# A change to a kernel

A Trainium2 kernel in raw Bass. Each change is traced through the code before it is run; then its result is given, and at the end why.

## The inputs

From the reference program:

~~~python
kernel_name = 'mk_adj_ffn_d1_adj_r2_10da6a'
_drawn_inputs = setup_inputs
def setup_inputs(seed: int=0):
    np.random.seed(seed)
    _w = jnp.asarray
    def _rec_inputs():
        import jax
        import jax.numpy as jnp
        _gk = jax.random.key(seed)
        x = -0.0002928 + 1 * jax.random.normal(jax.random.fold_in(_gk, 1), (128, 64, 128), jnp.float32)
        _a = jax.random.bernoulli(jax.random.fold_in(_gk, 2), 0.125, (64, 64))
        _a = jnp.logical_or(_a, jnp.swapaxes(_a, -1, -2))
        _a = jnp.logical_or(_a, jnp.eye(64, dtype=bool))
        adj = _a.astype(jnp.int32)
        return (x, adj)
    x, adj = _rec_inputs()
    def _L0_gnn_setup():
        import jax, jax.numpy as jnp
        import numpy as np
        ALPHA = 0.2
        key = jax.random.key(seed)
        k1, k2, k3, k4 = jax.random.split(key, 4)
        B, N, Din, Dout = (8, 1024, 128, 128)
        h = jax.random.normal(k1, (B, N, Din), dtype=jnp.float32)
        adj = jax.random.randint(k2, (N, N), 0, 2, dtype=jnp.int32)
        w_bound = float(np.sqrt(6.0 / (Din + Dout)))
        a_bound = float(np.sqrt(6.0 / (2 * Dout + 1)))
        W = jax.random.uniform(k3, (Din, Dout), dtype=jnp.float32, minval=-w_bound, maxval=w_bound)
        a = jax.random.uniform(k4, (2 * Dout, 1), dtype=jnp.float32, minval=-a_bound, maxval=a_bound)
        return {'h': h, 'adj': adj, 'W': W, 'a': a}
    _L0_gnn_all = _L0_gnn_setup()
    _L0_gnn_in = {k: v for k, v in _L0_gnn_all.items() if k in ('W', 'a')}
    del _L0_gnn_all
    def _L0_ffn_setup():
        import jax, jax.numpy as jnp
        import numpy as np
        B, S, D, H, E, K = (8, 4096, 128, 512, 8, 2)
        key = jax.random.key(seed)
        ks = jax.random.split(key, 7)
        s_in = 1.0 / np.sqrt(D)
        s_hid = 1.0 / np.sqrt(H)
        return {'x': jax.random.normal(ks[0], (B, S, D), dtype=jnp.float32), 'Wg': jax.random.uniform(ks[1], (E, D), jnp.float32, -s_in, s_in), 'bg': jax.random.uniform(ks[2], (E,), jnp.float32, -s_in, s_in), 'W1': jax.random.uniform(ks[3], (E, H, D), jnp.float32, -s_in, s_in), 'b1': jax.random.uniform(ks[4], (E, H), jnp.float32, -s_in, s_in), 'W2': jax.random.uniform(ks[5], (E, D, H), jnp.float32, -s_hid, s_hid), 'b2': jax.random.uniform(ks[6], (E, D), jnp.float32, -s_hid, s_hid)}
    _L0_ffn_all = _L0_ffn_setup()
    _L0_ffn_in = {k: v for k, v in _L0_ffn_all.items() if k in ('Wg', 'bg', 'W1', 'b1', 'W2', 'b2')}
    del _L0_ffn_all
    return {'x': x, 'adj': adj, 'L0_gnn_W': _L0_gnn_in['W'], 'L0_gnn_a': _L0_gnn_in['a'], 'L0_ffn_Wg': _L0_ffn_in['Wg'], 'L0_ffn_bg': _L0_ffn_in['bg'], 'L0_ffn_W1': _L0_ffn_in['W1'], 'L0_ffn_b1': _L0_ffn_in['b1'], 'L0_ffn_W2': _L0_ffn_in['W2'], 'L0_ffn_b2': _L0_ffn_in['b2']}
def setup_inputs(seed=0):
    import zlib
    import numpy as np
    out = dict(_drawn_inputs(seed))
    spreads = {}
    factors = {'L0_ffn_b1': 4.006, 'L0_ffn_b2': 3.186}
    for name, (base, spread) in spreads.items():
        noise = np.random.default_rng([zlib.crc32(name.encode()), seed]).standard_normal(out[name].shape)
        drawn = base * np.exp(spread * noise) if base else spread * noise
        out[name] = jnp.asarray(drawn.astype(out[name].dtype))
    for name, factor in factors.items():
        out[name] = (out[name] * factor).astype(out[name].dtype)
    return out
~~~

## The kernel

This version passes the check below. Parts that the changes do not touch are left out, as marked.

~~~python
import concourse.bass as bass
from concourse import mybir
from contextlib import ExitStack
F32 = mybir.dt.float32
F32R = mybir.dt.float32r
BF16 = mybir.dt.bfloat16
I32 = mybir.dt.int32
U32 = mybir.dt.uint32
ALU = mybir.AluOpType
ACT = mybir.ActivationFunctionType
AX = mybir.AxisListType.X
P = 128
NODES = 64
TOKENS = 128 * NODES
D = 128
H = 512
E = 8
SUB = 4
GROUP = SUB * P
GROUPS = TOKENS // GROUP
HC = H // P
WEIGHT, ID = D, D + 1
ROW = D + 2
# ... lines 24 to 26 left out
AHEAD = 4
BATCHES = [slice(0, 1), slice(1, AHEAD)]
BATCH = AHEAD - 1
# ... lines 30 to 44 stand in the diff
LOADS = 4
LEAD = 2
# ... lines 47 to 50 left out
C_EXPERT = C_BEFORE + P
# ... lines 52 to 70 stand in the diff
    with ctx:
        def sb(name, shape, dt=F32):
            return ctx.enter_context(nc.sbuf_tensor(name, shape, dt))
# ... lines 74 to 83 stand in the diff
        ident_b = sb("ident_b", [P, P], BF16)
# ... lines 85 to 102 left out
        w1_raw = sb("w1_raw", [P, E, H])
        w2_raw = sb("w2_raw", [P, E, HC, D])
        w1_hi = sb("w1_hi", [P, E, H], F32R)
        w1_lo = sb("w1_lo", [P, E, H], F32R)
        w2_hi = sb("w2_hi", [P, E, HC, D], F32R)
        w2_lo = sb("w2_lo", [P, E, HC, D], F32R)
        pad_rows = sb("pad_rows", [P, 2, SUB, ROW])
        x_all = sb("x_all", [P, GROUPS, SUB, D])
# ... lines 111 to 139 left out
        rows = [sb(f"rows{q}", [P, 2, SUB, ROW]) for q in range(2)]
# ... lines 141 to 144 left out
        gap = sb("gap", [P, SUB])
# ... lines 146 to 159 stand in the diff
        blocks_i = sb("blocks_i", [P, E], I32)
        blocks_r = sb("blocks_r", [P, E])
        blocks_m = sb("blocks_m", [P, E])
# ... lines 163 to 172 stand in the diff
        xl = sb("xl", [P, GROUP], F32R)
        meta = sb("meta", [P, META, SUB, 2])
        hr = [v[:, :, :].rearrange("p s d -> p (s d)") for v in (z, score, prob, prob_t)]
        hh = sb("hh", [P, HC, GROUP], F32R)
        hl = sb("hl", [P, HC, GROUP], F32R)
# ... lines 178 to 187 stand in the diff
        ps_gate_late = ps_setup[:, 128:128 + SUB * E]
        ps_x, ps_yt, ps_y = bank[0], bank[5], bank[6]
        ps_h = bank[1:5]
# ... lines 191 to 203 left out
        row_zeros = sem("row_zeros")
# ... lines 205 to 210 left out
        pads_ok = sem("pads_ok")
# ... lines 212 to 254 left out
        gap_ok = sem("gap_ok")
# ... lines 256 to 262 stand in the diff
        chosenb_ok = sem("chosenb_ok")
        rowid_ok = sem("rowid_ok")
        rowx_ok = sem("rowx_ok")
        rowp_ok = sem("rowp_ok")
        rank_ps = sem("rank_ps")
# ... lines 268 to 281 stand in the diff
        pairs_ok = sem("pairs_ok")
        pads_out = sem("pads_out")
        beyond_out = sem("beyond_out")
        xs_in = sem("xs_in")
        xs_ps = sem("xs_ps")
        xh_ok = sem("xh_ok")
        xl_ok = sem("xl_ok")
# ... lines 289 to 295 left out
        yb_ok = sem("yb_ok")
# ... lines 297 to 319 stand in the diff
            for t in range(end):
                at(t)
        def block_bound(eng, e):
            return eng.value_load(until_i[0:1, e:e + 1], min_val=SURE_BLOCKS + 1, max_val=MOST_BLOCKS)
# ... lines 324 to 334 stand in the diff
            eng.dma_start(xs[:, :, :], slots[bass.ds(first_row, GROUP), :].rearrange("(p s) r -> p s r", s=SUB)
                          ).then_inc(xs_in, 16)
        def sure_row(i):
            return i // 2 * CAP + i % 2 * GROUP
# ... lines 339 to 342 left out
        def _(sp):
            sp.dma_start(a_sb[:, :], a).then_inc(c_a, 16)
            sp.dma_start(cst[:, :], consts).then_inc(c_cst, 16)
            sp.dma_start(x_all[:, 0, :, :], x_groups[0]).then_inc(x_in[0], 16)
            sp.dma_start(wt_sb[:, :], wt).then_inc(c_wt, 16)
            sp.wait_ge(int_zeros, 1)
            sp.dma_start(adj_i[0:NODES, 0:NODES], adj).then_inc(c_adj0, 16)
            sp.dma_start(adj_i[NODES:P, NODES:P], adj).then_inc(c_adj1, 16)
            sp.dma_start(w_sb[:, :], w).then_inc(c_w, 16)
            sp.dma_start(x_all[:, 1, :, :], x_groups[1]).then_inc(x_in[1], 16)
            sp.dma_start(wg_sb[:, :], wg_t).then_inc(c_wg, 16)
            sp.dma_start(bg_sb[:, :], bg.partition_broadcast(P)).then_inc(c_bg, 16)
            for g in range(2, LOADS):
                sp.dma_start(x_all[:, g, :, :], x_groups[g]).then_inc(x_in[g], 16)
            with sp.Fori(1, GROUPS // LOADS) as m:
                for n in range(LOADS):
                    sp.wait_ge(x_in[n], 16 * m)
                    sp.dma_start(x_all[:, bass.ds(LOADS * m + n, 1), :, :],
                                 x_groups[bass.ds(LOADS * m + n, 1)].rearrange("g p s d -> p g s d")).then_inc(x_in[n], 16)
            sp.dma_start(w1_raw[:, :, :], w1_t).then_inc(c_w1, 16)
# ... lines 363 to 368 stand in the diff
                                         (SUB * g + SUB, 16 * 2 * SUB * m, 32 * g)]
                sp.wait_ge(xn2_ok, xn2_due)
                if later(m):
                    sp.wait_ge(rows_out[q], sent)
                if later(g):
# ... lines 374 to 379 stand in the diff
                for q in range(2):
# ... lines 381 to 386 left out
            sp.wait_ge(table_ok, 1)
            bounds = [SURE_BLOCKS]
# ... lines 389 to 391 left out
            for k in range(LEAD):
                sp.dma_start(slots[bass.ds(n + ((E - 1) * CAP + (k + 1) * GROUP), GROUP), :].rearrange("(p s) r -> p s r", s=SUB),
                             pad_rows[:, (E - 1) % 2, :, :]).then_inc(beyond_out, 16)
            for e in range(E - 1):
                bounds.append(block_bound(sp, e))
                sp.wait_ge(pads_out, 16 * max(e + 1, 2))
                with sp.Fori(bounds[e], bounds[e + 1]) as i:
                    row = nc.s_assert_within((i - bounds[e]) * GROUP + rest_row(e), rest_row(e), (e + 1) * CAP - GROUP,
                                             skip_runtime_bounds_check_because="an expert has at most TOKENS tokens")
                    load_block(sp, row, i)
            bounds.append(block_bound(sp, E - 1))
# ... lines 403 to 434 stand in the diff
                if gr is not None:
                    pool.wait_ge(slot_ok, gr + 1)
                    pool.wait_ge(rowx_ok, 32 * (gr + 1))
                    pool.sem_inc(stood, 1)
                    for k in range(2):
                        for j in range(SUB):
                            nc.gpsimd.indirect_dma_start(
                                out=slots, out_offset=bass.IndirectOffsetOnAxis(
# ... lines 443 to 483 stand in the diff
            act.wait_ge(c_cst, 16)
            nc.scalar.copy(act_scratch[:, :], cst[:, 0:1]).then_inc(yb_ok, FIRST)
            def high_halves(e):
# ... lines 487 to 490 left out
                nc.scalar.copy(w2_hi[:, bass.ds(e, 1), :, :].rearrange("p e c d -> p (e c d)"),
                               w2_raw[:, bass.ds(e, 1), :, :].rearrange("p e c d -> p (e c d)")).then_inc(hi_ok, 1)
# ... lines 493 to 535 left out
            def second_norm(gx, q):
# ... lines 537 to 539 left out
                for j in range(SUB):
                    nc.scalar.activation(xn2[q][:, j, :], x_all[:, bass.ds(gx, 1), j, :].rearrange("p g d -> p (g d)"), ACT.Identity, bias=shift[:, j:j + 1],
                                         scale=rstds[:, bass.ds(gx, 1), 0, j]).then_inc(xn2_ok, 1)
# ... lines 543 to 632 left out
            def pad(e):
                n = act.value_load(count_i[0:1, e:e + 1], min_val=0, max_val=TOKENS)
                act.dma_start(slots[bass.ds(n + e * CAP, GROUP), :].rearrange("(p s) r -> p s r", s=SUB),
                              pad_rows[:, e % 2, :, :]).then_inc(pads_out, 16)
            by_steps(act, step, GROUPS)
            drain()
            for i in range(2, SURE_BLOCKS):
# ... lines 640 to 645 left out
                if i == 3:
                    act.wait_ge(pads_ok, 2)
                    act.wait_ge(table_ok, 1)
# ... lines 649 to 651 left out
            bounds = [SURE_BLOCKS]
            for e in range(E):
# ... lines 654 to 656 left out
                with act.Fori(bounds[e], bounds[e + 1]) as i:
# ... lines 658 to 660 left out
                    if e == E - 1:
                        act.wait_ge(beyond_out, 16 * LEAD)
                        row = nc.s_assert_within((i - bounds[e]) * GROUP + (e * CAP + LEAD * GROUP), e * CAP + LEAD * GROUP,
                                                 (e + 1) * CAP + (LEAD - 1) * GROUP,
# ... lines 665 to 674 stand in the diff
            nc.vector.memset(sure[:, 0:SURE], 2.0)
# ... lines 676 to 681 stand in the diff
            nc.vector.memset(count_f[:, 0, :], 0.0).then_inc(start_ok, 1)
# ... lines 683 to 692 stand in the diff
            last.then_inc(a_rep_ok, 1)
# ... lines 694 to 698 left out
            def first_stats(b):
# ... lines 700 to 710 left out
                nc.vector.tensor_scalar(var1[:, BATCHES[b], :], mv1[:, BATCHES[b], :, 1], EPS, None, ALU.add).then_inc(var1_ok, 1)
            def first_rstd(b):
                n = BATCHES[b].stop - BATCHES[b].start
                dve.wait_ge(root1_ok, b + 1)
                nc.vector.tensor_tensor(square[:, 0:n, :], root[:, 0:n, :], root[:, 0:n, :], ALU.mult).then_inc(square1_ok, 1)
# ... lines 716 to 721 left out
            def add_counts(gr):
# ... lines 723 to 725 left out
                nc.vector.tensor_tensor(rank[:, :, :], ps_rank.rearrange("p (t e) -> p t e", t=SUB),
                                        base[:, :, :], ALU.add).then_inc(rank_ok, 1)
# ... lines 728 to 743 left out
            def write_slots(gr, q, m):
# ... lines 745 to 747 left out
                with nc.allow_low_precision(reason="one term of a sum is a slot's number, the others are zero"):
                    nc.vector.tensor_reduce(slot_i[q][:, :], slot_p[:, :, :, :].rearrange("p k t e -> p (k t) e"),
                                            AX, ALU.add).then_inc(slot_ok, 1)
# ... lines 751 to 755 left out
            def residual(gx):
                dve.wait_ge(u_ok, gx + 1)
                nc.vector.scalar_tensor_tensor(x_all[:, bass.ds(gx, 1), :, :].rearrange("p g s d -> p (g s) d"),
                                               u[:, :, :], -1.0,
                                               x_all[:, bass.ds(gx, 1), :, :].rearrange("p g s d -> p (g s) d"),
                                               ALU.add, ALU.add).then_inc(x2_ok, 1)
            def second_stats(gx):
                dve.wait_ge(x2_ok, gx + 1)
                dve.sem_inc(met, 1)
# ... lines 765 to 775 stand in the diff
                for j in range(SUB):
# ... lines 777 to 789 left out
            def choose(gl):
# ... lines 791 to 794 left out
                nc.vector.tensor_tensor(logit[:, :, :], gate.rearrange("p (t e) -> p t e", t=SUB),
                                        bg_sb[:, None, :].to_broadcast([P, SUB, E]), ALU.add).then_inc(logit_ok, 1)
                dve.wait_ge(logit_ok, gl + 1)
                dve.sem_inc(met, 1)
# ... lines 799 to 802 left out
                nc.vector.tensor_tensor(gap[:, :], top[:, :, 1], top[:, :, 0], ALU.subtract).then_inc(gap_ok, 1)
# ... lines 804 to 807 left out
                nc.vector.tensor_copy(top_f[:, :, :], top_i[:, :, 0:2].rearrange("p t k -> p k t")).then_inc(topf_ok, 1)
                dve.wait_ge(topf_ok, gl + 1)
# ... lines 810 to 818 stand in the diff
                    dve.wait_ge(rank_ps, gl)
                nc.vector.tensor_tensor(chosen_b[:, :, :], chosen[:, 0, :, :], chosen[:, 1, :, :], ALU.add
                                        ).then_inc(chosenb_ok, 1)
            def newton_1(gx):
                dve.wait_ge(root2_ok, gx + 1)
                n = norms(gx)
                nc.vector.tensor_tensor(square2[:, 0:n, :], root2[:, 0:n, :], root2[:, 0:n, :], ALU.mult).then_inc(square2_ok, 1)
# ... lines 826 to 830 left out
            def newton_3(gx):
# ... lines 832 to 835 left out
                nc.vector.scalar_tensor_tensor(rstds[:, bass.ds(gx, 1), 0:n, :].rearrange("p g k s -> p (g k) s"), square2[:, 0:n, :],
                                               1.5, root2[:, 0:n, :], ALU.add, ALU.mult).then_inc(rstd2_ok, 1)
# ... lines 838 to 842 left out
            def gap_sum(gl):
                dve.wait_ge(gape_ok, gl + 1)
                nc.vector.tensor_scalar(gap_1[:, :], gap_e[:, :], 1.0, None, ALU.add).then_inc(gap1_ok, 1)
            def first_weight(gl, q, m):
# ... lines 847 to 849 left out
                nc.vector.reciprocal(rows[1 - q][:, 0, :, WEIGHT], gap_1[:, :]).then_inc(p1_ok, 1)
            def second_weight(gl, q):
                dve.wait_ge(p1_ok, gl + 1)
# ... lines 853 to 864 stand in the diff
                    first_stats(0)
                if gr is not None:
# ... lines 867 to 869 left out
                if gx is not None and norms(gx) > 1:
                    of = gx + AHEAD
                    dve.wait_ge(x_in[of % LOADS], 16 * (of // LOADS + 1))
# ... lines 873 to 880 left out
                if g1 is not None:
                    dve.wait_ge(score_ok, g1 + 1)
                    nc.vector.tensor_reduce(neg_max[:, :], score[:, :, :], AX, ALU.max, negate=True).then_inc(neg_ok, 1)
# ... lines 884 to 886 left out
                if g0 is not None:
# ... lines 888 to 896 left out
                    if later(g0):
                        dve.wait_ge(xn1_ps, g0)
                    for j in range(SUB):
                        nc.vector.tensor_scalar(xn1[:, j, :], x_all[:, bass.ds(g0, 1), j, :].rearrange("p g d -> p (g d)"),
# ... lines 901 to 908 stand in the diff
                    choose(gl)
                if g1 is not None:
                    dve.wait_ge(exp_ok, SUB * g1 + SUB)
                    if later(g1):
# ... lines 913 to 945 left out
            def low_x(i):
                dve.wait_ge(xh_ok, i + 1)
                nc.vector.tensor_tensor(xl[:, :], ps_x[:, :], xh[:, :].bitcast(F32), ALU.subtract).then_inc(xl_ok, 1)
            def keep_meta(i):
# ... lines 950 to 961 stand in the diff
                                      ).then_inc(ys_ok, 1)
            def halve(i, c):
# ... lines 964 to 970 left out
                else:
# ... lines 972 to 983 stand in the diff
                                        ).then_inc(blocks_ok, 1)
                nc.vector.tensor_copy(count_i[:, :], count_f[:, GROUPS, :])
                dve.wait_ge(blocks_ok, 1)
                nc.vector.tensor_tensor(blocks_r[:, :], blocks_i[:, :], sure[:, :], ALU.subtract).then_inc(blocks_ok, 1)
# ... lines 988 to 996 stand in the diff
                last = GROUPS - 1
# ... lines 998 to 1001 left out
                low_x(0)
# ... lines 1003 to 1009 stand in the diff
                choose_both(last - 1)
# ... lines 1011 to 1021 left out
                add_bases(last - 1)
# ... lines 1023 to 1029 stand in the diff
                gap_sum(last)
                halve(1, 1)
                add_counts(last)
                add_bases(last)
# ... lines 1034 to 1040 stand in the diff
                write_slots(last, q, (t + 1) // 2)
                block_table()
            by_steps(dve, step, GROUPS + 1)
            drain()
# ... lines 1045 to 1104 stand in the diff
                for _ in range(n):
                    nc.tensor.matmul(tiles(ps_tp), ones_b[:, :], ones_b[:, None, :].to_broadcast([P, SUB, P]), start=True, stop=True)
# ... lines 1107 to 1275 left out
            pe.sem_inc(yt_ps, 1)
# ... lines 1277 to 1282 left out
            pe.wait_ge(table_ok, 1)
            bounds = [SURE_BLOCKS]
            for e in range(E):
                bounds.append(block_bound(pe, e))
                pe.wait_ge(lo_ok, e + 1)
# ... lines 1288 to 1300 stand in the diff
    from concourse.bass_utils import run_bass_kernel_spmd
    def laid(v):
# ... lines 1303 to 1309 stand in the diff
        "a": laid(np.asarray(L0_gnn_a).reshape(2, D).T),
        "wg_t": laid(np.asarray(L0_ffn_Wg).T),
        "bg": laid(np.asarray(L0_ffn_bg)),
        "w1_t": laid(w1.transpose(2, 0, 1)),
        "b1_t": laid(np.asarray(L0_ffn_b1).reshape(E, HC, P).transpose(2, 0, 1)),
        "w2_t": laid(w2.reshape(E, D, HC, P).transpose(3, 0, 2, 1)),
        "b2_t": laid(np.asarray(L0_ffn_b2).T),
        "consts": shape_constants(np),
# ... lines 1318 to 1324 stand in the diff
~~~

## The check

Each version is built for the chip and then run in the instruction-level simulator with its race detector on. The run must end, and the outputs must be finite and agree with the reference within bounds. A version can fail by a data race, a semaphore race, a deadlock, NaN or inf, wrong values, a read of memory that it has not written, or a refusal by the build. The simulator fills memory that was never written with NaN and refuses most reads of bytes that still belong to an earlier tile.

## Change 1, to the kernel above

~~~diff
--- before.py
+++ after.py
@@ -30,15 +30,13 @@
 FULL = TOKENS // GROUP
 BUFS = 4
 QUADS = 7
-POOL_SUMS = 4
-PE_SUMS = 7
-PE_FIRST = 4
 WARM_START, WARM_FIRST = 10, 8
 FILL_STEP, FILL_NORM = 3, 8
 SURE = 4
 SURE_BLOCKS = 2 * SURE
 SURE_GROUPS = 11
 MOST_BLOCKS = TOKENS * 2 // GROUP + 2 * E
+BLOCK_ROOM = 64
 STAGES = 5
 MASKED = -1e30
 META = 4
@@ -52,19 +50,19 @@
 C_BASE = C_EXPERT + 2 * SUB * E
 C_TOKEN = C_BASE + SUB * E
 C_PAD = C_TOKEN + 2 * SUB
-C_FULL = C_PAD + SUB
-C_END = C_FULL + FULL
+C_BLOCK = C_PAD + SUB
+C_END = C_BLOCK + BLOCK_ROOM
 def shape_constants(np):
     c = np.zeros((P, C_END), np.float32)
     c[:, C_IDENT:C_IDENT + P] = np.eye(P)
     c[:, C_BEFORE:C_BEFORE + P] = np.triu(np.ones((P, P)), 1)
     c[:, C_EXPERT:C_BASE] = np.tile(np.arange(E), 2 * SUB)
     c[:, C_BASE:C_TOKEN] = np.tile(np.arange(E) * CAP, SUB)
-    for k in range(2):
-        c[:, C_TOKEN + k * SUB:C_TOKEN + (k + 1) * SUB] = (np.arange(P)[:, None] * SUB + np.arange(SUB)[None, :]
-                                                           + k * TOKENS - GROUP)
-    c[:, C_PAD:C_FULL] = 2 * TOKENS + np.arange(P)[:, None] * SUB + np.arange(SUB)[None, :]
-    c[:, C_FULL:C_END] = GROUP * (np.arange(FULL) + 1)
+    rows = np.arange(P)[:, None] * SUB + np.arange(SUB)[None, :]
+    for q in range(2):
+        c[:, C_TOKEN + q * SUB:C_TOKEN + (q + 1) * SUB] = rows + (q - 2) * GROUP
+    c[:, C_PAD:C_BLOCK] = TOKENS + rows
+    c[:, C_BLOCK:C_END] = np.arange(BLOCK_ROOM)
     return c
 def gnn_moe_kernel(nc, x, adj, w, wt, a, wg_t, bg, w1_t, b1_t, w2_t, b2_t, consts, out):
     ctx = ExitStack()
@@ -74,10 +72,8 @@
         def sem(name):
             return ctx.enter_context(nc.semaphore(name))
         slots = nc.dram_tensor("expert_slots", [E * CAP + LEAD * GROUP, ROW], F32, kind="Internal").ap()
-        moe_rows = nc.dram_tensor("moe_rows", [2 * TOKENS + 2 * GROUP, D], F32, kind="Internal").ap()
-        moe_groups = moe_rows[0:2 * TOKENS, :].rearrange("(k g p s) d -> k g p (s d)", k=2, s=SUB, p=P)
-        x_groups = x.rearrange("(g s p) d -> g p s d", s=SUB, p=P)
-        out_groups = out.rearrange("(g s p) d -> g p s d", s=SUB, p=P)
+        x_groups = x.rearrange("(g p s) d -> g p s d", s=SUB, p=P)
+        out_groups = out.rearrange("(g p s) d -> g p s d", s=SUB, p=P)
         cst = sb("cst", [P, C_END])
         ident = cst[:, C_IDENT:C_IDENT + P]
         expert_no = cst[:, C_EXPERT:C_BASE].rearrange("p (k s e) -> p k s e", k=2, s=SUB)
@@ -146,14 +142,12 @@
         gap_e = sb("gap_e", [P, SUB])
         gap_1 = sb("gap_1", [P, SUB])
         top_f = sb("top_f", [P, 2, SUB])
-        above = sb("above", [P, SUB])
         chosen = sb("chosen", [P, 2, SUB, E])
         chosen_b = sb("chosen_b", [P, SUB, E], BF16)
         base = sb("base", [P, SUB, E])
         rank = sb("rank", [P, SUB, E])
         slot_p = sb("slot_p", [P, 2, SUB, E])
         slot_i = [sb(f"slot_i{q}", [P, 2 * SUB], I32) for q in range(2)]
-        token_f = sb("token_f", [P, 2, SUB])
         count_f = sb("count_f", [P, GROUPS + 1, E])
         count_i = sb("count_i", [P, E], I32)
         blocks_f = sb("blocks_f", [P, E])
@@ -163,10 +157,11 @@
         sure = sb("sure", [P, E])
         floor = sb("floor", [P, E])
         ones8 = sb("ones8", [P, E])
-        until_f = sb("until_f", [P, E])
+        until_f = sb("until_f", [P, E + 1])
         until_i = sb("until_i", [P, E + 2], I32)
-        late_f = sb("late_f", [P, GROUPS // 2 - 1, 2])
-        late_i = sb("late_i", [P, GROUPS // 2 - 1, 2], I32)
+        begun = sb("begun", [P, BLOCK_ROOM, E])
+        begin_f = sb("begin_f", [P, BLOCK_ROOM])
+        begin_i = sb("begin_i", [P, BLOCK_ROOM], I32)
         pairs_f = sb("pairs_f", [P, 1])
         xs = sb("xs", [P, SUB, ROW])
         xh = sb("xh", [P, GROUP], F32R)
@@ -178,10 +173,6 @@
         yb = sb("yb", [P, GROUP])
         ys = [hrelu, hexp, u, xn1]
         ysi = [sb(f"ysi{b}", [P, SUB], I32) for b in range(BUFS)]
-        def moe_in(k, g):
-            free = E if k == 0 else E - 1
-            home = ((w1_raw, w2_raw), (w1_hi, w1_lo, w2_hi))[k][g // free][:, g % free]
-            return home.bitcast(F32) if len(home.shape) == 2 else home.bitcast(F32).rearrange("p c d -> p (c d)")
         bank = [ctx.enter_context(nc.psum_tensor(f"bank{n}", [P, 512], F32)) for n in range(8)]
         ps_t1, ps_z, ps_wh, ps_tp, ps_av, ps_t3, ps_route, ps_setup = bank
         ps_gate, ps_rank, ps_count = ps_route[:, 0:SUB * E], ps_setup[:, 0:SUB * E], ps_setup[:, 64:64 + E]
@@ -256,7 +247,6 @@
         gape_ok = sem("gape_ok")
         gap1_ok = sem("gap1_ok")
         topf_ok = sem("topf_ok")
-        above_ok = sem("above_ok")
         p1_ok = sem("p1_ok")
         p2_ok = sem("p2_ok")
         chosen_ok = sem("chosen_ok")
@@ -268,14 +258,15 @@
         rank_ok = sem("rank_ok")
         met = sem("met")
         slotp_ok = sem("slotp_ok")
-        token_ok = sem("token_ok")
         slot_ok = sem("slot_ok")
         base_ok = sem("base_ok")
         count_ok = sem("count_ok")
         blocks_ok = sem("blocks_ok")
-        late_ok = sem("late_ok")
+        begin_ok = sem("begin_ok")
+        ids_ok = sem("ids_ok")
         landed = sem("landed")
-        pool_sum_ok = sem("pool_sum_ok")
+        x2_out = sem("x2_out")
+        all_met = sem("all_met")
         floor_ok = sem("floor_ok")
         sure_out = sem("sure_out")
         table_ok = sem("table_ok")
@@ -297,23 +288,15 @@
         yt_ps = sem("yt_ps")
         ys_ok = sem("ys_ok")
         stood = sem("stood")
-        sum_ok = sem("sum_ok")
-        pe_sum_ok = sem("pe_sum_ok")
-        final_ok = sem("final_ok")
-        out_ok = sem("out_ok")
-        due_met = sem("due_met")
-        moe_got, moe_got1 = ([sem(f"{n}{g}") for g in range(GROUPS)] for n in ("moe_got", "moe_got1_"))
         x_in = [sem(f"x_in{n}") for n in range(LOADS)]
         rows_out = [sem(f"rows_out{q}") for q in range(2)]
-        scattered = [sem(f"scattered{b}") for b in range(BUFS)]
+        added = [sem(f"added{h}") for h in range(2)]
         def tiles(ap):
             return ap[:, :].rearrange("p (t j) -> p t j", t=SUB)
         def later(n):
             return not isinstance(n, int) or n > 0
         def norms(gx):
             return 2 if not isinstance(gx, int) or gx + AHEAD < GROUPS else 1
-        pe_groups = range(PE_FIRST, PE_FIRST + PE_SUMS)
-        sum_banks = [bank[n] for n in range(8) if n != 5]
         def by_steps(eng, step, end=GROUPS + STAGES - 1):
             def at(t):
                 step(t, [t - n if 0 <= t - n < GROUPS else None for n in range(STAGES)], t % 2, t // 2)
@@ -324,11 +307,8 @@
         def pairs_and_rest(eng):
             eng.wait_ge(pairs_ok, 1)
             return [eng.value_load(until_i[0:1, E + n:E + n + 1], min_val=1, max_val=most) for n, most in ((0, 2 * E), (1, 2))]
-        def all_sent(eng, pairs, rest):
-            for b in range(2):
-                eng.wait_ge(scattered[b], pairs * (16 * SUB) + 16 * SUB * QUADS)
-            eng.wait_ge(scattered[2], rest * (16 * SUB) + 16 * SUB * QUADS)
-            eng.wait_ge(scattered[3], 16 * SUB * (QUADS + 1))
+        def rows_in(i):
+            return 16 * (SUB // 2) * i
         def load_block(eng, first_row, i):
             eng.wait_ge(xs_ps, i + FIRST)
             eng.wait_ge(meta_ok, i + FIRST)
@@ -363,6 +343,10 @@
             sp.dma_start(w2_raw[:, :, :, :], w2_t).then_inc(c_w2, 16)
             sp.dma_start(b1_sb[:, :, :], b1_t).then_inc(c_b1, 16)
             sp.dma_start(b2_sb[:, :], b2_t).then_inc(c_b2, 16)
+            sp.wait_ge(row_zeros, 1)
+            for k in range(2):
+                sp.dma_start(out[TOKENS + k * GROUP:TOKENS + (k + 1) * GROUP, :].rearrange("(p s) d -> p s d", s=SUB),
+                             pad_rows[:, k, :, 0:D]).then_inc(x2_out, 16)
             def pass_on(m, q):
                 g = 2 * m + q
                 xn2_due, sent, passed = [v if isinstance(v, int) else nc.snap(v) for v in
@@ -374,6 +358,8 @@
                     sp.wait_ge(rowx_ok, passed)
                 for k in range(2):
                     sp.dma_start(rows[q][:, k, :, 0:D], xn2[q][:, :, :]).then_inc(rowx_ok, 16)
+                sp.dma_start(out_groups[bass.ds(g, 1)].rearrange("g p s d -> p g s d"), x_all[:, bass.ds(g, 1), :, :]
+                             ).then_inc(x2_out, 16)
             for q in range(2):
                 pass_on(0, q)
             with sp.Fori(1, SURE_GROUPS // 2 + 1) as m:
@@ -403,32 +389,26 @@
             sp.wait_ge(pads_out, 16 * E)
             for n in range(LEAD):
                 load_block(sp, (E - 1) * CAP + n * GROUP, bounds[E - 1] + n)
-            def read_plane(k, g):
-                sp.dma_start(moe_in(k, g), moe_groups[k, g]).then_inc((moe_got, moe_got1)[k][g], 16)
-            sp.wait_ge(late_ok, 4)
-            for k in range(2):
-                for h in range(GROUPS // 2):
-                    due = bounds[E - 1 + k]
-                    if h < GROUPS // 2 - 1:
-                        due = sp.value_load(late_i[0:1, h:h + 1, k], min_val=1, max_val=MOST_BLOCKS)
-                    sp.wait_ge(landed, due)
-                    sp.sem_inc(due_met, 1)
-                    for g in (2 * h, 2 * h + 1):
-                        read_plane(k, g)
+            sp.wait_ge(xs_in, (bounds[E] + LEAD) * 16)
+            sp.sem_inc(all_met, 1)
         @block.gpsimd
         def _(pool):
             nc.gpsimd.memset(adj_i[:, :], 0).then_inc(int_zeros, 1)
             nc.gpsimd.memset(pad_rows[:, :, :, :], 0.0).then_inc(row_zeros, 1)
             pool.wait_ge(c_cst, 16)
             pool.wait_ge(row_zeros, 1)
-            nc.gpsimd.tensor_copy(pad_rows[:, 0, :, ID].bitcast(I32), cst[:, C_PAD:C_FULL]).then_inc(pads_ok, 1)
-            nc.gpsimd.tensor_scalar(pad_rows[:, 1, :, ID].bitcast(I32), cst[:, C_PAD:C_FULL], float(GROUP), None, ALU.add).then_inc(pads_ok, 1)
+            nc.gpsimd.tensor_copy(pad_rows[:, 0, :, ID].bitcast(I32), cst[:, C_PAD:C_BLOCK]).then_inc(pads_ok, 1)
+            nc.gpsimd.tensor_scalar(pad_rows[:, 1, :, ID].bitcast(I32), cst[:, C_PAD:C_BLOCK], float(GROUP), None, ALU.add).then_inc(pads_ok, 1)
+            for q in range(2):
+                for k in range(2):
+                    last = nc.gpsimd.tensor_copy(rows[q][:, k, :, ID].bitcast(I32), cst[:, C_TOKEN + q * SUB:C_TOKEN + (q + 1) * SUB])
+            last.then_inc(ids_ok, 1)
             pool.wait_ge(pads_ok, 2)
             for n in range(LOADS):
                 pool.wait_ge(x_in[n], 16 * (GROUPS // LOADS))
             for i in range(SURE_BLOCKS):
                 nc.gpsimd.dma_start(slots[sure_row(i):sure_row(i) + GROUP, :].rearrange("(p s) r -> p s r", s=SUB),
-                                    pad_rows[:, i // 2 % 2, :, :]).then_inc(sure_out, 16)
+                                    pad_rows[:, i % 2, :, :]).then_inc(sure_out, 16)
             pool.wait_ge(sure_out, 16 * SURE_BLOCKS)
             def step(t, groups, q, m):
                 gr = groups[4]
@@ -443,41 +423,40 @@
                                     ap=slot_i[q][:, k * SUB + j:k * SUB + j + 1], axis=0),
                                 in_=rows[q][:, k, j, :], in_offset=None).then_inc(rows_out[q], 16)
             by_steps(pool, step)
-            def send_rows(i, b, landings=()):
+            def send_rows(i, b, expert_begins):
                 pool.wait_ge(ys_ok, i + (FIRST + 2))
+                if later(i):
+                    pool.wait_ge(added[0], rows_in(i))
+                if later(expert_begins):
+                    pool.wait_ge(added[1], expert_begins)
                 pool.sem_inc(stood, 1)
                 for t in range(SUB):
-                    if t == SUB // 2 and landings:
-                        for of, sent in landings:
-                            pool.wait_ge(scattered[of], sent * (16 * SUB))
+                    if t == SUB // 2:
+                        if later(i):
+                            pool.wait_ge(added[1], rows_in(i))
                         pool.sem_inc(landed, 1)
                     nc.gpsimd.indirect_dma_start(
-                        out=moe_rows, out_offset=bass.IndirectOffsetOnAxis(ap=ysi[b][:, t:t + 1], axis=0),
-                        in_=ys[b][:, t, :], in_offset=None).then_inc(scattered[b], 16)
-            def pool_sum(g):
-                pool.wait_ge(moe_got[g], 16)
-                x2 = x_all[:, g, :, :].rearrange("p s d -> p (s d)")
-                nc.gpsimd.tensor_tensor(x2, x2, moe_in(0, g), ALU.add).then_inc(pool_sum_ok, 1)
-            with pool.Fori(0, QUADS) as m:
+                        out=out, out_offset=bass.IndirectOffsetOnAxis(ap=ysi[b][:, t:t + 1], axis=0),
+                        in_=ys[b][:, t, :], in_offset=None, compute_op=ALU.add).then_inc(added[t // (SUB // 2)], 16)
+            def sends(i, b):
+                begins = pool.value_load(begin_i[0:1, bass.ds(i, 1)], min_val=rows_in(SURE_BLOCKS), max_val=rows_in(MOST_BLOCKS))
+                send_rows(i, b, begins)
+            pool.wait_ge(x2_out, 16 * (GROUPS + 2))
+            for i in range(SURE_BLOCKS):
+                send_rows(i, i % BUFS, rows_in(i // 2 * 2))
+            pool.wait_ge(begin_ok, 1)
+            with pool.Fori(SURE_BLOCKS // BUFS, QUADS) as m:
                 for b in range(BUFS):
-                    send_rows(BUFS * m + b, b)
-            for b in range(BUFS - 1):
-                pool.wait_ge(scattered[b], QUADS * (16 * SUB))
-            pool.sem_inc(landed, BUFS * QUADS - 1)
+                    sends(BUFS * m + b, b)
             pairs, rest = pairs_and_rest(pool)
+            with pool.Fori(0, rest) as r:
+                sends(r + BUFS * QUADS, 2)
             with pool.Fori(0, pairs) as n:
-                send_rows(2 * n + BUFS * QUADS, 0, ((3, QUADS), (1, n + QUADS)))
-                send_rows(2 * n + (BUFS * QUADS + 1), 1, ((0, n + (QUADS + 1)),))
-            with pool.Fori(0, rest) as r:
-                send_rows(2 * pairs + r + BUFS * QUADS, 2, ((1, pairs + QUADS), (2, r + QUADS)))
-            send_rows(2 * pairs + rest + BUFS * QUADS, 3)
-            pool.wait_ge(scattered[2], (rest + QUADS) * (16 * SUB))
-            pool.sem_inc(landed, 1)
-            pool_sum(GROUPS - POOL_SUMS)
-            pool.wait_ge(scattered[3], (QUADS + 1) * (16 * SUB))
-            pool.sem_inc(landed, 1)
-            for g in range(GROUPS - POOL_SUMS + 1, GROUPS):
-                pool_sum(g)
+                for b in range(2):
+                    sends(2 * n + rest + (BUFS * QUADS + b), b)
+            sends(2 * pairs + rest + BUFS * QUADS, 3)
+            for h in range(2):
+                pool.wait_ge(added[h], rows_in(2 * pairs + rest + (BUFS * QUADS + 1)))
         @block.scalar
         def _(act):
             nc.scalar.preload_act_table_set("natural_log_exp_and_others")
@@ -665,10 +644,6 @@
                                                  skip_runtime_bounds_check_because="an expert has at most TOKENS tokens")
                         load_block(act, row, i + LEAD)
                     result(i, e)
-            for g in range(GROUPS):
-                act.wait_ge(final_ok, g + 1)
-                act.dma_start(out_groups[g], x_all[:, g, :, :]).then_inc(out_ok, 16)
-            act.wait_ge(out_ok, 16 * GROUPS)
         @block.vector
         def _(dve):
             nc.vector.memset(ones_b[:, :], 1.0).then_inc(ones_ok, 1)
@@ -676,6 +651,7 @@
             nc.vector.memset(sure[:, SURE:E], 0.0)
             nc.vector.memset(floor[:, 0:SURE], 2.0 * GROUP)
             nc.vector.memset(floor[:, SURE:E], 0.0)
+            nc.vector.memset(until_f[:, 0:1], float(SURE_BLOCKS))
             nc.vector.memset(ones8[:, :], 1.0).then_inc(meta_ok, FIRST)
             nc.vector.memset(yb[:, :], 0.0).then_inc(ys_ok, FIRST + 1)
             nc.vector.memset(meta[:, :, :, :], 0.0)
@@ -683,10 +659,9 @@
             dve.wait_ge(c_cst, 16)
             nc.vector.tensor_copy(ident_b[:, :], ident)
             nc.vector.tensor_copy(before_b[:, :], cst[:, C_BEFORE:C_BEFORE + P])
-            nc.vector.tensor_copy(token_f[:, :, :], cst[:, C_TOKEN:C_PAD].rearrange("p (k s) -> p k s", k=2))
             nc.vector.tensor_copy(base[:, :, :], cst[:, C_BASE:C_TOKEN].rearrange("p (t e) -> p t e", t=SUB)).then_inc(base_ok, 1)
             dve.wait_ge(start_ok, 1)
-            nc.vector.tensor_copy(meta[:, META - 1, :, 1].bitcast(I32), cst[:, C_PAD:C_FULL])
+            nc.vector.tensor_copy(meta[:, META - 1, :, 1].bitcast(I32), cst[:, C_PAD:C_BLOCK])
             dve.wait_ge(c_a, 16)
             for k in range(2):
                 last = nc.vector.tensor_scalar(a_rep[:, k, :], ones_b[:, :], a_sb[:, k:k + 1], None, ALU.mult)
@@ -765,11 +740,6 @@
                 for j in range(SUB):
                     last = nc.vector.bn_stats(bn2[:, j, :], x_all[:, bass.ds(gx, 1), j, :].rearrange("p g d -> p (g d)"))
                 last.then_inc(stats2_ok, 1)
-            def next_tokens(gl):
-                if later(gl):
-                    dve.wait_ge(rowid_ok, gl)
-                    dve.wait_ge(token_ok, gl)
-                nc.vector.tensor_scalar(token_f[:, :, :], token_f[:, :, :], float(GROUP), None, ALU.add).then_inc(token_ok, 1)
             def second_var(gx):
                 dve.wait_ge(stats2_ok, gx + 1)
                 dve.sem_inc(met, 1)
@@ -810,9 +780,6 @@
                 nc.vector.tensor_tensor(chosen[:, :, :, :], expert_no,
                                         top_f[:, :, :, None].to_broadcast([P, 2, SUB, E]), ALU.is_equal
                                         ).then_inc(chosen_ok, 1)
-                if later(gl):
-                    dve.wait_ge(rowid_ok, gl)
-                nc.vector.tensor_tensor(above[:, :], top_f[:, 0, :], top_f[:, 1, :], ALU.is_gt).then_inc(above_ok, 1)
             def choose_both(gl):
                 dve.wait_ge(chosen_ok, gl + 1)
                 if later(gl):
@@ -853,12 +820,12 @@
                 nc.vector.tensor_tensor(rows[1 - q][:, 1, :, WEIGHT], gap_e[:, :], rows[1 - q][:, 0, :, WEIGHT], ALU.mult
                                         ).then_inc(p2_ok, 1)
             def row_ids(gl, q):
-                dve.wait_ge(token_ok, gl + 1)
-                dve.wait_ge(above_ok, gl + 1)
-                nc.vector.scalar_tensor_tensor(rows[1 - q][:, 0, :, ID].bitcast(I32), above[:, :], float(TOKENS), token_f[:, 0, :],
-                                               ALU.mult, ALU.add)
-                nc.vector.scalar_tensor_tensor(rows[1 - q][:, 1, :, ID].bitcast(I32), above[:, :], -float(TOKENS), token_f[:, 1, :],
-                                               ALU.mult, ALU.add).then_inc(rowid_ok, 1)
+                if later(gl):
+                    dve.wait_ge(rowid_ok, gl)
+                else:
+                    dve.wait_ge(ids_ok, 1)
+                ids = rows[1 - q][:, :, :, ID].bitcast(I32)
+                nc.vector.tensor_scalar(ids, ids, float(2 * GROUP), None, ALU.add).then_inc(rowid_ok, 1)
             def step(t, groups, q, m):
                 g0, g1, gx, gl, gr = groups
                 if isinstance(t, int) and t == 0:
@@ -901,8 +868,6 @@
                                                 mean_of[:, :, j], rstd_of[:, :, j],
                                                 ALU.subtract, ALU.mult
                                                 ).then_inc(xn1_ok, 1)
-                if gl is not None:
-                    next_tokens(gl)
                 if gx is not None:
                     second_var(gx)
                 if gl is not None:
@@ -950,12 +915,10 @@
                 dve.wait_ge(xs_in, 16 * (i + 1))
                 nc.vector.tensor_copy(meta[:, bass.ds(i & (META - 1), 1), :, :].rearrange("p n t k -> p (n t) k"),
                                       xs[:, :, WEIGHT:ROW]).then_inc(meta_ok, 1)
-            def weigh(i, b, sent):
+            def weigh(i, b):
                 kept = (i + META) & (META - 1)
                 dve.wait_ge(meta_ok, i + FIRST + 1)
                 dve.wait_ge(yt_ps, i + 2)
-                if later(sent):
-                    dve.wait_ge(scattered[b], sent * (16 * SUB))
                 nc.vector.tensor_tensor(ys[b][:, :, :], tiles(ps_yt), meta[:, bass.ds(kept, 1), :, 0].rearrange("p n t -> p (n t)")
                                         [:, :, None].to_broadcast([P, SUB, D]), ALU.mult)
                 nc.vector.tensor_copy(ysi[b][:, :], meta[:, bass.ds(kept, 1), :, 1].rearrange("p n t -> p (n t)").bitcast(I32)
@@ -972,12 +935,14 @@
                     dve.wait_ge(hh_odd_ok, HC // 2 * i + (c // 2 + 1))
                 nc.vector.tensor_tensor(hl[:, c, :], hr[c], hh[:, c, :].bitcast(F32), ALU.subtract
                                         ).then_inc(hl_ok, 1)
-            def turn(i, b, sent):
+            def turn(i, b, waits=()):
                 dve.wait_ge(ys_ok, i + 1 + FIRST)
                 for c in range(HC):
                     halve(i + 1, c)
                 low_x(i + 2)
-                weigh(i, b, sent)
+                for of, due in waits:
+                    dve.wait_ge(of, due)
+                weigh(i, b)
             def block_table():
                 dve.wait_ge(count_ok, GROUPS)
                 nc.vector.tensor_scalar(blocks_i[:, :], count_f[:, GROUPS, :], 0.5 * GROUP - 0.5, 1.0 / GROUP, ALU.add, ALU.mult
@@ -988,9 +953,9 @@
                 dve.wait_ge(blocks_ok, 2)
                 nc.vector.tensor_scalar(blocks_m[:, :], blocks_r[:, :], 1.0, None, ALU.max).then_inc(blocks_ok, 1)
                 dve.wait_ge(blocks_ok, 3)
-                nc.vector.tensor_tensor_scan(until_f[:, :], ones8[:, :], blocks_m[:, :], float(SURE_BLOCKS), ALU.mult, ALU.add).then_inc(blocks_ok, 1)
+                nc.vector.tensor_tensor_scan(until_f[:, 1:E + 1], ones8[:, :], blocks_m[:, :], float(SURE_BLOCKS), ALU.mult, ALU.add).then_inc(blocks_ok, 1)
                 dve.wait_ge(blocks_ok, 4)
-                nc.vector.tensor_copy(until_i[:, 0:E], until_f[:, :]).then_inc(table_ok, 1)
+                nc.vector.tensor_copy(until_i[:, 0:E], until_f[:, 1:E + 1]).then_inc(table_ok, 1)
             def drain():
                 t = GROUPS + 1
                 q, m = t % 2, t // 2
@@ -1003,7 +968,6 @@
                 elu_sum(last)
                 residual(last)
                 second_stats(last)
-                next_tokens(last - 1)
                 second_var(last)
                 halve(0, 0)
                 choose(last - 1)
@@ -1023,7 +987,6 @@
                 write_slots(last - 1, 1 - q, (t + 1) // 2)
                 halve(0, 3)
                 low_x(1)
-                next_tokens(last)
                 choose(last)
                 choose_both(last)
                 halve(1, 0)
@@ -1034,7 +997,7 @@
                 halve(1, 2)
                 halve(1, 3)
                 low_x(2)
-                weigh(0, 0, 0)
+                weigh(0, 0)
                 first_weight(last, 1 - q, (t + 1) // 2)
                 second_weight(last, 1 - q)
                 row_ids(last, 1 - q)
@@ -1045,60 +1008,43 @@
             for b in range(1, BUFS):
                 if b > 1:
                     low_halves(b)
-                turn(b, b, 0)
-            nc.vector.tensor_scalar(until_i[:, E:E + 1], until_f[:, E - 1:E], 0.5, 0.75 - FULL, ALU.mult, ALU.add
+                turn(b, b)
+            nc.vector.tensor_scalar(until_i[:, E:E + 1], until_f[:, E:E + 1], 0.5, 0.75 - FULL, ALU.mult, ALU.add
                                     ).then_inc(blocks_ok, 1)
             dve.wait_ge(blocks_ok, 5)
             nc.vector.tensor_copy(pairs_f[:, :], until_i[:, E:E + 1]).then_inc(blocks_ok, 1)
             dve.wait_ge(blocks_ok, 6)
-            nc.vector.scalar_tensor_tensor(blocks_f[:, 0:1], pairs_f[:, :], -2.0, until_f[:, E - 1:E], ALU.mult, ALU.add
+            nc.vector.scalar_tensor_tensor(blocks_f[:, 0:1], pairs_f[:, :], -2.0, until_f[:, E:E + 1], ALU.mult, ALU.add
                                            ).then_inc(blocks_ok, 1)
             dve.wait_ge(blocks_ok, 7)
             nc.vector.tensor_scalar(until_i[:, E + 1:E + 2], blocks_f[:, 0:1], float(BUFS * QUADS + 1), None, ALU.subtract
                                     ).then_inc(pairs_ok, 1)
-            nc.vector.tensor_scalar(late_f[:, :, :], count_f[:, 2:GROUPS:2, E - 2:E], float(GROUP - 1), 1.0 / GROUP, ALU.add, ALU.mult
-                                    ).then_inc(late_ok, 1)
-            dve.wait_ge(late_ok, 1)
-            nc.vector.tensor_scalar(late_i[:, :, :], late_f[:, :, :], 0.5 - 0.5 / GROUP, None, ALU.subtract).then_inc(late_ok, 1)
-            dve.wait_ge(late_ok, 2)
-            nc.vector.tensor_copy(late_f[:, :, :], late_i[:, :, :]).then_inc(late_ok, 1)
-            dve.wait_ge(late_ok, 3)
-            nc.vector.tensor_tensor(late_i[:, :, :], late_f[:, :, :], until_f[:, None, E - 3:E - 1].to_broadcast([P, GROUPS // 2 - 1, 2]), ALU.add
-                                    ).then_inc(late_ok, 1)
+            nc.vector.tensor_tensor(begun[:, :, :], cst[:, C_BLOCK:C_END][:, :, None].to_broadcast([P, BLOCK_ROOM, E]),
+                                    until_f[:, None, 0:E].to_broadcast([P, BLOCK_ROOM, E]), ALU.is_ge).then_inc(blocks_ok, 1)
+            dve.wait_ge(blocks_ok, 8)
+            nc.vector.tensor_tensor(begun[:, :, :], begun[:, :, :], until_f[:, None, 0:E].to_broadcast([P, BLOCK_ROOM, E]), ALU.mult
+                                    ).then_inc(blocks_ok, 1)
+            dve.wait_ge(blocks_ok, 9)
+            nc.vector.tensor_reduce(begin_f[:, :], begun[:, :, :], AX, ALU.max).then_inc(blocks_ok, 1)
+            dve.wait_ge(blocks_ok, 10)
+            nc.vector.tensor_scalar(begin_i[:, :], begin_f[:, :], float(rows_in(1)), None, ALU.mult
+                                    ).then_inc(begin_ok, 1)
             with dve.Fori(1, BUFS + 1) as m:
                 for b in range(BUFS):
-                    turn(BUFS * m + b, b, m)
+                    turn(BUFS * m + b, b, ((landed, BUFS * m + (b - 2)),))
                 low_halves(m + 3)
             with dve.Fori(BUFS + 1, QUADS) as m:
                 for b in range(BUFS):
-                    turn(BUFS * m + b, b, m)
+                    turn(BUFS * m + b, b, ((landed, BUFS * m + (b - 2)),))
             pairs, rest = pairs_and_rest(dve)
+            with dve.Fori(0, rest) as r:
+                i = r + BUFS * QUADS
+                turn(i, 2, ((added[0], rows_in(i)), (added[1], rows_in(i))))
             with dve.Fori(0, pairs) as n:
                 for b in range(2):
-                    turn(2 * n + (BUFS * QUADS + b), b, n + QUADS)
-            with dve.Fori(0, rest) as r:
-                turn(2 * pairs + r + BUFS * QUADS, 2, r + QUADS)
-            def low_sum(g):
-                dve.wait_ge(moe_got[g], 16)
-                x2 = x_all[:, g, :, :].rearrange("p s d -> p (s d)")
-                nc.vector.tensor_tensor(x2, x2, moe_in(0, g), ALU.add).then_inc(sum_ok, 1)
-            for g in range(PE_FIRST):
-                low_sum(g)
-            weigh(2 * pairs + rest + BUFS * QUADS, 3, QUADS)
-            for g in range(PE_FIRST + PE_SUMS, GROUPS - POOL_SUMS):
-                low_sum(g)
-            for g in range(GROUPS):
-                dve.wait_ge(moe_got1[g], 16)
-                x2 = x_all[:, g, :, :].rearrange("p s d -> p (s d)")
-                low = x2
-                if g in pe_groups:
-                    dve.wait_ge(pe_sum_ok, g - PE_FIRST + 1)
-                    low = sum_banks[g - PE_FIRST][:, :]
-                elif g >= GROUPS - POOL_SUMS:
-                    dve.wait_ge(pool_sum_ok, g - (GROUPS - POOL_SUMS) + 1)
-                else:
-                    dve.wait_ge(sum_ok, GROUPS - POOL_SUMS - PE_SUMS)
-                nc.vector.tensor_tensor(x2, low, moe_in(1, g), ALU.add).then_inc(final_ok, 1)
+                    i = 2 * n + rest + (BUFS * QUADS + b)
+                    turn(i, b, ((landed, i),))
+            weigh(2 * pairs + rest + BUFS * QUADS, 3)
         @block.tensor
         def _(pe):
             def warm(n):
@@ -1288,13 +1234,6 @@
                 with pe.Fori(bounds[e], bounds[e + 1]) as i:
                     expert_block(i, e)
             transpose_y(bounds[E] - 1)
-            pe.wait_ge(xh_ok, bounds[E] + 1)
-            pe.wait_ge(xl_ok, bounds[E] + 1)
-            for g in pe_groups:
-                tile = sum_banks[g - PE_FIRST][:, :]
-                pe.wait_ge(moe_got[g], 16)
-                nc.tensor.matmul(tile, ident, x_all[:, g, :, :].rearrange("p s d -> p (s d)"), start=True, stop=False)
-                nc.tensor.matmul(tile, ident, moe_in(0, g), start=False, stop=True).then_inc(pe_sum_ok, 1)
 def kernel(x, adj, L0_gnn_W, L0_gnn_a, L0_ffn_Wg, L0_ffn_bg, L0_ffn_W1, L0_ffn_b1, L0_ffn_W2, L0_ffn_b2):
     import numpy as np
     import concourse.bacc as bacc
@@ -1303,7 +1242,7 @@
         return np.ascontiguousarray(v)
     w1, w2 = np.asarray(L0_ffn_W1), np.asarray(L0_ffn_W2)
     arrays = {
-        "x": laid(np.asarray(x).reshape(TOKENS, D)),
+        "x": laid(np.asarray(x).reshape(GROUPS, SUB, P, D).transpose(0, 2, 1, 3).reshape(TOKENS, D)),
         "adj": laid(np.asarray(adj)),
         "w": laid(np.asarray(L0_gnn_W)),
         "wt": laid(np.asarray(L0_gnn_W).T),
@@ -1318,7 +1257,8 @@
     }
     nc = bacc.Bacc("TRN2", target_bir_lowering=False, num_devices=1)
     aps = {n: nc.dram_tensor(n, v.shape, mybir.dt.from_np(v.dtype), kind="ExternalInput").ap() for n, v in arrays.items()}
-    out = nc.dram_tensor("out", (TOKENS, D), F32, kind="ExternalOutput").ap()
+    out = nc.dram_tensor("out", (TOKENS + 2 * GROUP, D), F32, kind="ExternalOutput").ap()
     gnn_moe_kernel(nc, **aps, out=out)
     r = run_bass_kernel_spmd(nc, [arrays], core_ids=[0])
-    return r.results[0]["out"].reshape(128, NODES, D)
+    rows = r.results[0]["out"][0:TOKENS].reshape(GROUPS, P, SUB, D)
+    return laid(rows.transpose(0, 2, 1, 3)).reshape(128, NODES, D)
~~~

### Trace

1. Hunks, in order.
- Constants: the `*_SUMS` names go, `BLOCK_ROOM = 64` arrives, and `C_FULL` becomes `C_BLOCK` (0..63). `C_TOKEN` and `C_PAD` get new values.
- DRAM: `moe_rows` goes. `x_groups` and `out_groups` become `(g p s)`.
- SBUF: `above`, `token_f` and `late_*` go. `until_f` grows to E+1; `begun`, `begin_f` and `begin_i` are new.
- Semaphores: `begin_ok`, `ids_ok`, `x2_out`, `all_met` and `added[2]` are new; `scattered` and `moe_got` go.
- SP: zero rows and each group's x2 go to `out`, and a final `xs_in` wait is added.
- Pool: IDs are prewritten in `rows`, sure pads use `i % 2`, and sends become accumulating scatters into `out`.
- ACT: the output DMAs go.
- DVE: IDs advance in place, `turn` takes explicit waits, a begin table is added, `rest` precedes `pairs`, and the sums go.
- PE: the sums go.
- Host: x is permuted in and the result is permuted out.

2. Layout. The host's `reshape(GROUPS, SUB, P, D).transpose(0, 2, 1, 3)` puts original (g,s,p) at row 512g+4p+s, and `(g p s)` reads it back as [p,s]. Partition p of tile s therefore holds the same token as before. The return path does the inverse over 16·128·4 = 8192 rows. Layout is consistent.

3. Token IDs. At step t, gl = t-3, so gl's parity is 1-q and `rows[1 - q]` is gl's buffer. The initial value is `rows + (q - 2) * GROUP`: buffer 0 holds r-1024, buffer 1 holds r-512.
- First `row_ids` adds 1024: gl=0 gives r, gl=1 gives r+512. gl=2 gives r+1024 and gl=15 gives r+7680, with maximum 8191.
- Who writes before the first read? Pool does, and gl=0 has `dve.wait_ge(ids_ok, 1)`. gl=1 comes later on the same queue.
- The four Pool copies signal only on the last. Each Q7 core takes instructions in sequence and the last completes when all eight cores have, so the earlier ones are done.
- SP writes only columns 0:D, and WEIGHT is another column, so nothing clobbers ID.
- Could an ID be rewritten while the scatter of gl-2 still reads it? In `drain`, `row_ids` follows `first_weight`, which writes WEIGHT of the same buffer. Its waits are among left-out lines; the earlier ID writes stood at the same place, so the hazard is not new.
- The removed `rowid_ok` wait in `choose` guarded `above`, and those in `next_tokens` guarded `token_f`; both buffers are gone.

4. Initial contents of `out`. SP writes 2 zero chunks (rows 8192..9215) after `row_zeros`, and one x2 chunk per group after `xn2_ok`. ACT's second norm reads `x_all` after the residual's chain, so x2 is final by then. Total is 16·18, equal to `x2_out, 16 * (GROUPS + 2)`, and Pool waits for exactly that before any add. No later printed line writes `x_all`. The loop tail of `pass_on` is left out.

5. Accumulate ordering. The Trainium skill's DMA page says an accumulate reads and later writes its destination with nothing holding the bytes, so overlapping rows must be separated by a completion wait. Each block adds 32 to `added[0]` (t=0,1) and 32 to `added[1]` (t=2,3).
- Block i's first half waits `added[0] >= 32i`, exactly everything issued there.
- Its second half waits `added[1] >= 32i`, also exact.
- At block start `added[1] >= 32*begin`. Can increments from block i-1 fill this count early? Block i-1's second half was issued only after `added[1] >= 32(i-1)`, so for begin ≤ i-1 the value is already truly met; for begin = i it is the full total. The wait is sound.
- Between blocks, what overlaps is the second half of i-1 with the first half of i, only inside one expert, where tokens are distinct.

6. Pad rows, the remaining way to repeat an index. Expert e's sure blocks 2e and 2e+1 now use different pad halves through `i % 2`. The later `pad(e)` run is 512 distinct IDs. It sits in blocks 8 and up, where begin ≥ 8 forces 256 on `added[1]`. For experts 4..7 the last block holds a subset of one run. Adjacent experts are separated by begin. Within one DMA the IDs are distinct, as that page requires. Pads carry weight 0.

7. Begin table. `until_f[:, 0]` = 8, and the scan writes 1..8 from initial value 8, so entry e is where expert e's rest begins. `is_ge`, multiply and max give the begin of block i's expert; times 32 gives 256 for i = 8.
- `blocks_ok` counts 1..4 in `block_table`, then 5, 6, 7 and now 8, 9, 10; each wait matches.
- Index bound: pairs ≤ 16 and rest ≤ 2, so the last index is 32+2+28 = 62 < 64; inside `pairs` it is 30+2+29 = 61.
- Operands are fp32 (the output `begin_i` int32) in SBUF from partition 0 on VectorE, which is legal. The runtime-indexed `value_load` is a new form on which the Trainium skill does not say.

8. Block count. B = 36: pairs = round(18+0.75-16) = 3, rest = 36-6-29 = 1. Blocks 28 (rest), 29..34 (pairs) and 35 (last) cover 36. B = 37: pairs 3, rest 2, last 36. Pool and DVE use the same new order and the same buffers.

9. Reuse of `ys[b]`/`ysi[b]`. `landed >= n` means send n-1 reached its middle, so blocks ≤ n-2 have landed in both halves.
- Quads: i=4 waits 2, so block 0 is done; i=27 waits 25, so block 23 is done.
- Rest: i=28 waits for all of 0..27; i=29 for block 28 too.
- Pairs: i waits `landed >= i`, so i-2 is done, the previous user of that buffer. The first pair needs blocks 24 and 25, already complete.
- Last, buffer 3, has no wait of its own. Its previous user is 27. The turn before waited `landed >= i-1`, completing blocks ≤ i-3; i ≥ 28+1+2 = 31, so 27 is covered.

10. Deadlock question: Pool holds send 8 until `begin_ok`. DVE issues the table after turn(3), which waits on no add. DVE's m=1 turns need `landed` 2..5, m=2 starts at 6, and Pool reaches 8 before its own wait for the table. `rest` turn i needs only sends before i, whose `ys_ok` is already given. No cycle appears.

11. Ends. SP waits `(bounds[E] + LEAD) * 16`: sure 8, SP's loads to bounds[7]+1, and ACT's to bounds[8]+1 sum to bounds[8]+2. Pool's final waits are 32B on each `added`. Removed PE and ACT waits guarded sums and output. Space grows by about 2.6 KiB; the full total cannot be formed. Accumulate is issued from GpSimd, as the Trainium skill's DMA page demands. Whether left-out lines use `C_FULL` cannot be seen; none printed does.

12. Weighing. No fault was found. The riskiest new access is the accumulate on `out` rows shared by two experts, closed by `pool.wait_ge(added[1], expert_begins)` with the exact `added[0]` wait. Residual risk lies in the runtime-indexed load and the unseen lines. A pass is expected.

Verdict before the run: it passes the check (chance of passing: 85 in 100).

### Result

The version passed the check. It also gave the right result on a Trainium2 chip.

## Why change 1 passed

A near version failed with a semaphore race:

~~~text
SemaphoreRace: The program ends on core 0 but no engine of the core is ordered after these semaphore increments. Wait for each on core 0 before the program ends (a plain Pool drain also waits for Pool's own DMAs):
  semaphore $193 xs_in: Activation (I-2814) (incremented it to 608)
~~~

From that version to this one:

~~~diff
--- before.py
+++ after.py
@@ -267,4 +267,5 @@
         landed = sem("landed")
         x2_out = sem("x2_out")
+        all_met = sem("all_met")
         floor_ok = sem("floor_ok")
         sure_out = sem("sure_out")
@@ -389,4 +390,6 @@
             for n in range(LEAD):
                 load_block(sp, (E - 1) * CAP + n * GROUP, bounds[E - 1] + n)
+            sp.wait_ge(xs_in, (bounds[E] + LEAD) * 16)
+            sp.sem_inc(all_met, 1)
         @block.gpsimd
         def _(pool):
~~~

The easiest place to break was the end of the program. Loads run LEAD = 2 blocks ahead of the last block used: ACT issues `load_block(act, row, i + LEAD)` up to block `bounds[E] + 1`, so `xs_in` ends at (`bounds[E]` + 2)·16. The near version's message shows 608 = 38·16, so `bounds[E]` is 36 there. It says that no engine is ordered after that Activation increment. Every printed use of the loaded rows needs fewer loads; the deepest is the last turn's `low_x(i + 2)`, which needs block `bounds[E]`, the 37th load. `sp.wait_ge(xs_in, (bounds[E] + LEAD) * 16)` waits for exactly the 38th, and `sp.sem_inc(all_met, 1)` follows it. The rule, that an increment such as this DMA's be waited for before the end, comes from the message.

The old kernel had other tail waits, among them ACT's `act.wait_ge(out_ok, 16 * GROUPS)`. Neither the printed lines nor a run shows which wait ordered the last load there.

The accumulating scatters hold too. Each half waits for its full count, `rows_in(i)`, and `pool.wait_ge(added[1], expert_begins)` separates experts. This follows the DMA page's rule that an accumulate must wait for an earlier access of the same bytes.

The trace in hindsight. Step 11 decided the point that the near run isolates: it summed the loads to `bounds[8]+2`, the awaited count. It did not say why an unused prefetch needs a waiter, and step 12 named the accumulate instead. Steps 5, 8 and 9 recount correctly: 32 per block and half, 36 blocks as 28 + 1 + 6 + 1, and reuse after the previous send has landed.

Step 6 placed pads "in blocks 8 and up"; for the sure experts that needs a count of at least 1024, which rests on left-out lines around `floor`. Step 3 also leaned on left-out waits in `first_weight`, and step 4 on left-out calls of `pass_on`. The result settles the runtime-indexed `value_load`, the unseen uses of `C_FULL`, and the fit in SBUF.

To carry over. When a change removes a kernel's final output transfers and their waits, recount every DMA semaphore to its last increment, prefetches past the last block included, and find a wait that orders some engine after that full count before the program ends (for Pool's own DMAs a plain Pool drain also serves).
